# A change to a kernel

A Trainium2 kernel in raw Bass. Each change is traced through the code before it is run; then its result is given, and at the end why.

## The inputs

The reference program's inputs, by name, type and shape:

~~~text
x: float32 [128, 128, 128]
adj: float32 [128, 128]
L0_gnn_edge_bias: float32 [128, 128]
L0_gnn_gate_weight: float32 [128, 1]
L0_gnn_bias_gate: float32 [128, 1]
L0_gnn_out_edge_bias: float32 [128, 128]
L0_gnn_out_gate_weight: float32 [128, 1]
L0_gnn_out_bias_gate: float32 [128, 1]
L0_gnn_loop_gate: float32 [128, 1]
L1_gnn_Wg0: float32 [128, 128]
L1_gnn_bg0: float32 [128]
L1_gnn_Wg1: float32 [128, 128]
L1_gnn_bg1: float32 [128]
L1_gnn_Wih: float32 [4, 512, 128]
L1_gnn_Whh: float32 [4, 512, 128]
L1_gnn_bih: float32 [4, 512]
L1_gnn_bhh: float32 [4, 512]
L2_gnn_W1: float32 [256, 128]
L2_gnn_b1: float32 [256]
L2_gnn_g1: float32 [256]
L2_gnn_be1: float32 [256]
L2_gnn_W2: float32 [128, 256]
L2_gnn_b2: float32 [128]
L2_gnn_g2: float32 [128]
L2_gnn_be2: float32 [128]
L3_gnn_W: float32 [128, 384]
~~~

## The kernel

This version passes the check below. Parts that the changes do not touch are left out, as marked.

~~~python
from contextlib import ExitStack
import concourse.bass as bass
from concourse import mybir
F32 = mybir.dt.float32
ALU = mybir.AluOpType
ACT = mybir.ActivationFunctionType
AX = mybir.AxisListType.X
B, N, D = 128, 128, 128
GB = 4
S = 2
NIT = B // (GB * S)
NG = B // GB
C = GB * N
H1 = 2
NH, HD = 4, 32
EPS = 1e-5
MASKED = -3.0e38
MAXW = 4
GI, GF, GG, GO = range(4)
class Steps:
    def __init__(self, *names):
        self.at = {n: k + 1 for k, n in enumerate(names)}
        self.total = len(names)
    def done(self, it, name):
        return it * self.total + (self.total + self.at[name])
    def done_before(self, it, name):
        return it * self.total + self.at[name]
UNITS = [(1, 0, N, 0, GB // 2), (1, 0, N, GB // 2, GB // 2)]
UNITS += [(p, j, N // p, 0, GB) for p in range(2, MAXW + 1) for j in range(p)]
NU = len(UNITS)
PRE_PE = Steps("gates", "in", "out", "x1t", "xw0", "ax0", "xw1", "ax1")
PRE_DVE = Steps("gates", "in", "acc_in", "out", "acc_out", "y", "stats", "aggr", "x1", "xw0", "xw1")
PRE_ACT = Steps("gates", "loop", "x1t", "h1", "h2")
PRE_POOL = Steps("veps", "rstd")
CELL_PE = Steps(*[f"{u}{x}" for u in range(NU) for x in ("ig", "fo")])
CELL_ACT = Steps(*[f"{u}{x}" for u in range(NU) for x in (("i", "g", "o", "t") if UNITS[u][1] == 0 else ("i", "g", "f", "o", "t"))])
CELL_DVE = Steps(*[f"{u}{x}" for u in range(NU) for x in (("c", "h") if UNITS[u][1] == 0 else ("ig", "fc", "c", "h"))])
POST_PE = Steps("hT", "agg", "w1a", "w1b")
POST_DVE = Steps("y", "stats", "aggr", "x2", "bna", "bnb")
POST_ACT = Steps("agg")
POST_POOL = Steps("veps", "rstd")
KEEP = Steps("keep")
MLP_PE = Steps("w1a", "w1b", "w2")
MLP_ACT = Steps("h0", "h1", "out")
MLP_DVE = Steps("bn")
FILL = {
# ... lines 47 to 57 left out
SHIFT = {"pre": 1, "keep": 0, "post": -1}
IN_PE, IN_ACT = Steps("zt"), Steps("z", "x3")
IN_DVE, IN_POOL = Steps("y", "stats", "aggr"), Steps("veps", "rstd", "mr", "shift")
QKV_PE, QKV_ACT = Steps("x3t", "q", "k", "v"), Steps("x3t", "q", "k", "v")
ATT_PE = Steps("sc0", "sc1", "sc2", "sc3", "pt0", "pt1", "pv0", "pt2", "pv1", "pt3", "pv2", "pv3")
ATT_ACT = Steps("exp0", "exp1", "pt0", "exp2", "pt1", "exp3", "pt2", "pt3")
ATT_DVE = Steps("m0", "max0", "m1", "max1", "m2", "max2", "m3", "max3")
ATT_POOL = Steps("sub0", "sub1", "sub2", "sub3")
SAVE_ACT = Steps("x3k")
OUT_DVE, OUT_POOL, OUT_ACT = Steps("rec", "att", "stats", "aggr"), Steps("y", "veps", "rstd", "mr", "shift"), Steps("out")
def exists(it):
    return not isinstance(it, int) or 0 <= it < NIT
def over(eng, body, ahead=1):
    for it in range(-ahead, 1):
        body(it)
    with eng.Fori(1, NIT - ahead) as it:
        body(it)
    for it in range(NIT - ahead, NIT + 1):
        body(it)
def build(nc, t, out):
    x2_dram = nc.dram_tensor("x2_dram", (N, B, D), F32, kind="Internal").ap()
    with ExitStack() as top:
        def sb(name, shape, ctx=top):
            return ctx.enter_context(nc.sbuf_tensor(name, shape, F32))
        def sem(name, ctx=top):
            return ctx.enter_context(nc.semaphore(name))
        def flat(ap):
            return ap.rearrange("p a b -> p (a b)")
        bank = [top.enter_context(nc.psum_tensor(f"bank{k}", [128, 512], F32)) for k in range(8)]
# ... lines 87 to 92 left out
        w3 = sb("w3", [128, 3 * D])
        mask = sb("mask", [128, 128])
# ... lines 95 to 100 left out
        def settle(eng):
            eng.sem_inc(carrier, 1)
        with ExitStack() as one:
# ... lines 104 to 146 left out
                    def _(sp):
                        for dst, src in loads:
                            sp.dma_start(dst[:], src).then_inc(consts_in, 16)
                        sp.dma_start(gate_b[:, 0:2], t["gate_b"]).then_inc(consts_in, 16)
                        sp.wait_ge(consts_in, 16 * (len(loads) + 1))
                    @block.gpsimd
                    def _(pool):
                        pool.memset(ident[:], 0.0).then_inc(pool_set, 1)
                        pool.memset(minus_half[:], -0.5).then_inc(pool_set, 1)
                        pool.wait_ge(pool_set, 2)
                        pool.affine_select(out=ident[:], in_=ident[:], compare_op=ALU.not_equal, fill=1.0, base=0,
                                           pattern=[[-1, 128]], channel_multiplier=1).then_inc(pool_set, 1)
                        pool.memset(gate_b[:, 2:3], 0.0).then_inc(pool_set, 1)
                        pool.wait_ge(dve_set, 11)
                        pool.tensor_tensor(deg[:, 4:5], deg[:, 3:4], minus_half[:, 0:1], ALU.pow).then_inc(pool_set, 1)
                    @block.vector
                    def _(dve):
                        done = [0]
                        def step(ins):
                            done[0] += 1
                            ins.then_inc(dve_set, 1)
                            dve.wait_ge(dve_set, done[0])
                        dve.wait_ge(consts_in, 16 * (len(loads) + 1))
                        dve.wait_ge(pool_set, 3)
                        step(nc.vector.tensor_scalar(tmp[:], adjT[:], 0.0, None, ALU.is_gt))
                        step(nc.vector.scalar_tensor_tensor(tmp2[:], adjT[:], 0.0, tmp[:], ALU.min, ALU.add))
                        step(nc.vector.tensor_tensor(w_inT[:], tmp2[:], adjT[:], ALU.mult))
                        step(nc.vector.tensor_scalar(tmp[:], adj[:], 0.0, None, ALU.is_gt))
                        step(nc.vector.scalar_tensor_tensor(origin[:], adj[:], 0.0, tmp[:], ALU.min, ALU.add))
                        step(nc.vector.tensor_tensor(w_outT[:], origin[:], adjT[:], ALU.mult))
                        step(nc.vector.tensor_tensor(an[:], adj[:], ident[:], ALU.add))
                        step(nc.vector.reduce_sum(deg[:, 0:1], an[:], AX))
                        step(nc.vector.tensor_tensor(tmp[:], adjT[:], ident[:], ALU.add))
                        step(nc.vector.tensor_tensor(tmp2[:], ident[:], an[:], ALU.mult))
                        nc.vector.reduce_sum(deg[:, 1:2], tmp[:], AX)
                        nc.vector.reduce_sum(deg[:, 2:3], tmp2[:], AX).then_inc(dve_link, 1)
                        dve.wait_ge(dve_link, 1)
                        nc.vector.tensor_tensor(deg[:, 5:6], deg[:, 1:2], deg[:, 2:3], ALU.subtract).then_inc(dve_link, 1)
                        dve.wait_ge(dve_link, 2)
                        step(nc.vector.tensor_tensor(deg[:, 3:4], deg[:, 0:1], deg[:, 5:6], ALU.add))
                        step(nc.vector.tensor_scalar(mask[:], adj[:], 0.0, MASKED, ALU.is_equal, ALU.mult))
                        step(nc.vector.tensor_tensor(b_cell[:], bih[:], bhh[:], ALU.add))
                        dve.wait_ge(pool_set, 5)
                        step(nc.vector.tensor_scalar(tmp[:], ident[:], deg[:, 4:5], None, ALU.mult))
                        dve.wait_ge(pe_set, 1)
                        step(nc.vector.tensor_scalar(a_hatT[:], bank[0][:, 0:128], deg[:, 4:5], None, ALU.mult))
                    @block.tensor
                    def _(pe):
                        pe.wait_ge(dve_set, 14)
                        pe.matmul(bank[0][:, 0:128], an[:], tmp[:], start=True, stop=True).then_inc(pe_set, 1)
# ... lines 197 to 203 left out
            PB = [bank[0], bank[1]]
            QB = [bank[2], bank[3]]
            PT, QT = [tile[0], tile[1]], [tile[2], tile[3]]
            GATE = [[bank[4], bank[5]], [bank[6], bank[7]]]
# ... lines 208 to 225 left out
                def _(sp):
                    for s in range(S):
                        sp.sem_inc(x2_out[s], 16)
                        sp.sem_inc(agg_out[s], 16)
                    def body(it):
                        if exists(it - 1):
                            for s in range(S):
                                sp.wait_ge(post_dve[s], POST_DVE.done(it - 1, "x2"))
                                settle(sp)
                                sp.dma_start(x2_dram[:, group(it - 1, s), :], x2[s][:]).then_inc(x2_out[s], 16)
                                sp.wait_ge(post_act[s], POST_ACT.done(it - 1, "agg"))
                                settle(sp)
                                sp.dma_start(agg_all[:, group(it - 1, s), :], agg[s][:]).then_inc(agg_out[s], 16)
                        if exists(it + 2):
                            for s in range(S):
                                sp.wait_ge(pre_dve[s], PRE_DVE.done_before(it + 2, "y"))
                                settle(sp)
                                sp.wait_ge(pre_pe[s], PRE_PE.done_before(it + 2, "gates"))
                                settle(sp)
                                sp.dma_start(x_t[s][:], t["x_t"][:, group(it + 2, s), :]).then_inc(x_in[s], 16)
                                sp.dma_start(x_f[s][:], t["x_f"][:, group(it + 2, s), :]).then_inc(x_in[s], 16)
                    for it in (-2, -1, 0):
                        body(it)
                    with sp.Fori(1, NIT - 2) as it:
                        body(it)
                    for it in (NIT - 2, NIT - 1, NIT):
                        body(it)
                    for s in range(S):
                        sp.wait_ge(agg_out[s], 16 * NIT + 16)
                        sp.wait_ge(x2_out[s], 16 * NIT + 16)
# ... lines 256 to 346 left out
                    def piece(stage, it, s, name):
                        if stage != "keep":
                            (pre if stage == "pre" else post)(it, s, name)
# ... lines 350 to 510 left out
                    def piece(stage, it, s, name):
                        if stage != "keep":
                            (pre if stage == "pre" else post)(it, s, name)
                    over(dve, body_of(cell, piece))
                @block.gpsimd
                def _(pool):
                    for s in range(S):
                        pool.sem_inc(pre_pool[s], PRE_POOL.total)
                        pool.sem_inc(keep_pool[s], KEEP.total)
                        pool.sem_inc(post_pool[s], POST_POOL.total)
                    def rstd(r, mv, done, steps, it):
                        settle(pool)
                        pool.tensor_scalar(r[:], mv[:, :, 1], EPS, None, ALU.add).then_inc(done, 1)
                        pool.wait_ge(done, steps.done(it, "veps"))
                        pool.tensor_tensor(r[:], r[:], minus_half[:], ALU.pow).then_inc(done, 1)
                    def piece(stage, it, s, name):
                        if stage == "pre" and name == "stats":
                            pool.wait_ge(pre_dve[s], PRE_DVE.done(it, "aggr"))
                            rstd(ln_r[s], ln_mv[s], pre_pool[s], PRE_POOL, it)
                        elif name == "stats":
                            pool.wait_ge(post_dve[s], POST_DVE.done(it, "aggr"))
                            rstd(post_r[s], post_mv[s], post_pool[s], POST_POOL, it)
                        elif name == "keep":
                            pool.wait_ge(post_dve[s], POST_DVE.done_before(it, "y"))
                            settle(pool)
                            pool.wait_ge(pre_dve[s], PRE_DVE.done(it, "x1"))
                            settle(pool)
                            pool.tensor_copy(x1k[s][:], x1[s][:]).then_inc(keep_pool[s], 1)
                    over(pool, body_of(lambda it, s, u, inside: inside(), piece))
# ... lines 540 to 562 left out
        def bn_pool(pool, s_dve, s_pool, n, var, scale):
            pool.wait_ge(s_dve, n)
            pool.tensor_scalar(scale, var, EPS, None, ALU.add).then_inc(s_pool, 1)
            pool.wait_ge(s_pool, 1)
            pool.tensor_tensor(scale, scale, minus_half[:, 0:n], ALU.pow).then_inc(s_pool, 1)
# ... lines 568 to 578 left out
                def _(pool):
                    bn_pool(pool, bn1_dve, bn1_pool, H1, bn1_mv[:, :, 1], bn1_scale[:])
                @block.tensor
                def _(pe):
                    for s in range(S):
                        pe.sem_inc(mlp_pe[s], MLP_PE.total)
                    with pe.Fori(0, NIT) as it:
                        for s in range(S):
                            for h in range(H1):
                                pe.wait_ge(mlp_act[s], MLP_ACT.done_before(it, f"h{h}"))
                                settle(pe)
                                pe.matmul(W1B[s][h][:], w1T[:, h * 128:(h + 1) * 128], cols(it, s), start=True,
                                          stop=True).then_inc(mlp_pe[s], 1)
                        for s in range(S):
                            pe.wait_ge(mlp_act[s], MLP_ACT.done_before(it, "out"))
                            pe.wait_ge(mlp_dve[s], MLP_DVE.done_before(it, "bn"))
                            for h in range(H1):
                                pe.wait_ge(mlp_act[s], MLP_ACT.done(it, f"h{h}"))
                                last = pe.matmul(W2B[s][:], w2T[:, h, :], hid1[s][:, h, :], start=(h == 0),
                                                 stop=(h == H1 - 1))
                            last.then_inc(mlp_pe[s], 1)
                @block.scalar
                def _(act):
                    for s in range(S):
                        act.sem_inc(mlp_act[s], MLP_ACT.total)
                    act.wait_ge(bn1_dve, BN1_DONE)
                    with act.Fori(0, NIT) as it:
                        for s in range(S):
                            for h, name in enumerate(("w1a", "w1b")):
                                act.wait_ge(mlp_pe[s], MLP_PE.done(it, name))
                                act.activation(hid1[s][:, h, :], W1B[s][h][:], ACT.Relu, bias=bn1_shift[:, h:h + 1],
                                               scale=bn1_scale[:, h:h + 1]).then_inc(mlp_act[s], 1)
                        for s in range(S):
                            act.wait_ge(mlp_dve[s], MLP_DVE.done(it, "bn"))
                            settle(act)
                            act.activation(cols(it, s), W2B[s][:].rearrange("p (b n) -> p b n", b=GB),
                                           ACT.Copy).then_inc(mlp_act[s], 1)
                @block.vector
                def _(dve):
                    for s in range(S):
                        dve.sem_inc(mlp_dve[s], MLP_DVE.total)
                    n = bn_dve(dve, bn1_dve, bn1_pool, H1, [bn1_stats[:, h, :, :].rearrange("p a b -> p (a b)") for h in range(H1)],
                               [bn1_mv[:, h, :] for h in range(H1)], bn1_par[:, 0, :], bn1_par[:, 1, :], bn1_par[:, 2, :],
                               bn1_scale[:], bn1_shift[:])
                    assert n == BN1_DONE
                    with dve.Fori(0, NIT) as it:
                        for s in range(S):
                            dve.wait_ge(mlp_pe[s], MLP_PE.done(it, "w2"))
                            settle(dve)
                            dve.bn_stats(bn2_stats[:, bass.ds(it * S + s, 1), :].rearrange("p a b -> p (a b)"),
                                         W2B[s][:]).then_inc(mlp_dve[s], 1)
        with ExitStack() as three:
            def sb3(name, shape):
                return sb(name, shape, three)
            bn2_dve, bn2_pool = sem("bn2_dve", three), sem("bn2_pool", three)
            ones_set = sem("ones_set", three)
            x2_in, out_done = ([sem(f"{n}{s}", three) for s in range(S)] for n in ("x2_in", "out_done"))
            in_pe, in_act, in_dve, in_pool, qkv_pe, qkv_act, att_pe, att_act, att_dve, att_pool, save_act, out_dve, out_pool, out_act = (
                [sem(f"{n}{s}", three) for s in range(S)]
                for n in ("in_pe", "in_act", "in_dve", "in_pool", "qkv_pe", "qkv_act", "att_pe", "att_act", "att_dve",
                          "att_pool", "save_act", "out_dve", "out_pool", "out_act"))
            x2b = [sb3(f"x2b{s}", [128, GB, D]) for s in range(S)]
            z, ya, yc, x3, x3k, x3T, qT, kT, fin = ([sb3(f"{n}{s}", [128, GB, D]) for s in range(S)]
                                                    for n in ("z", "ya", "yc", "x3_", "x3k", "x3T", "qT", "kT", "fin"))
            v = [sb3(f"v{s}", [128, GB, NH, HD + 1]) for s in range(S)]
            pr = [[sb3(f"pr{s}{h}", [128, GB, N]) for h in range(NH)] for s in range(S)]
            prT = [sb3(f"prT{k}", [128, GB, N]) for k in range(2)]
            mx = [sb3(f"mx{s}", [128, NH, GB]) for s in range(S)]
            rec = [sb3(f"rec{s}", [128, GB, NH]) for s in range(S)]
            in_s, out_s = ([sb3(f"{n}{s}", [128, GB, 6]) for s in range(S)] for n in ("in_s", "out_s"))
            in_mv, out_mv = ([sb3(f"{n}{s}", [128, GB, 2]) for s in range(S)] for n in ("in_mv", "out_mv"))
            in_r, out_r, in_mr, out_mr, in_sh, out_sh = ([sb3(f"{n}{s}", [128, GB]) for s in range(S)]
                                                         for n in ("in_r", "out_r", "in_mr", "out_mr", "in_sh", "out_sh"))
            PTB = [tile[0], tile[1]]
            OB = [bank[6 + k][:, 0:2 * NH * (HD + 1)].rearrange("p (b h e) -> p b h e", b=2, h=NH) for k in range(2)]
            SB, ST = bank[2:6], tile[2:6]
            X3T_T, Q_B, K_B, V_B, Z_T = 0, 1, 2, 1, 0
            BN2_DONE = 1 + 5
            SCALE = float(1.0 / HD ** 0.5)
            def group3(it, s):
                return bass.ds(it * (S * GB) + s * GB, GB)
            def shift(it, s, n):
                return it + (s + n) // S, (s + n) % S
            def halves(slot):
                def body(it):
                    for s in range(S):
                        for h in range(NH):
                            slot(it, s, h)
                return body
            def each(it, s, n, piece, *args):
                jt, js = shift(it, s, n)
                if exists(jt):
                    piece(jt, js, *args)
            def head(it, s, h, lag, piece):
                n = (h - lag) // NH
                each(it, s, n, piece, (h - lag) % NH)
            with nc.Block() as block:
                @block.sync
                def _(sp):
                    for s in range(S):
                        sp.sem_inc(out_done[s], 16)
                    def load(it, s):
                        sp.wait_ge(in_dve[s], IN_DVE.done_before(it, "y"))
                        settle(sp)
                        sp.dma_start(x2b[s][:], x2_dram[:, group3(it, s), :]).then_inc(x2_in[s], 16)
                    def store(it, s):
                        sp.wait_ge(out_act[s], OUT_ACT.done(it, "out"))
                        settle(sp)
                        sp.dma_start(out[:, group3(it, s), :], fin[s][:]).then_inc(out_done[s], 16)
                    def body(it):
                        for s in range(S):
                            each(it, s, 4, load)
                            each(it, s, -2, store)
                    over(sp, body, 2)
                    for s in range(S):
                        sp.wait_ge(out_done[s], 16 * NIT + 16)
                @block.gpsimd
                def _(pool):
                    for sems, steps in ((in_pool, IN_POOL), (att_pool, ATT_POOL), (out_pool, OUT_POOL)):
                        for s in range(S):
                            pool.sem_inc(sems[s], steps.total)
                    for s in range(S):
                        pool.memset(v[s][:, :, :, HD:HD + 1], 1.0).then_inc(ones_set, 1)
                    bn_pool(pool, bn2_dve, bn2_pool, 1, bn2_mv[:, 1:2], bn2_scale[:])
                    def scale_shift(r, mr, sh, mv, done, steps, it):
                        settle(pool)
                        pool.tensor_scalar(r[:], mv[:, :, 1], EPS, None, ALU.add).then_inc(done, 1)
                        pool.wait_ge(done, steps.done(it, "veps"))
                        pool.tensor_tensor(r[:], r[:], minus_half[:], ALU.pow).then_inc(done, 1)
                        pool.wait_ge(done, steps.done(it, "rstd"))
                        pool.tensor_tensor(mr[:], r[:], mv[:, :, 0], ALU.mult).then_inc(done, 1)
                        pool.wait_ge(done, steps.done(it, "mr"))
                        settle(pool)
                        pool.tensor_scalar(sh[:], mr[:], -1.0, None, ALU.mult).then_inc(done, 1)
                    def sub(it, s, h):
                        pool.wait_ge(att_dve[s], ATT_DVE.done(it, f"max{h}"))
                        pool.tensor_tensor(pr[s][h][:], pr[s][h][:], mx[s][:, h, :].unsqueeze(2).broadcast_to([128, GB, N]),
                                           ALU.subtract).then_inc(att_pool[s], 1)
                    def in_norm(it, s):
                        pool.wait_ge(in_act[s], IN_ACT.done_before(it, "x3"))
                        pool.wait_ge(in_dve[s], IN_DVE.done(it, "aggr"))
                        scale_shift(in_r[s], in_mr[s], in_sh[s], in_mv[s], in_pool[s], IN_POOL, it)
                    def residual(it, s):
                        pool.wait_ge(save_act[s], SAVE_ACT.done(it, "x3k"))
                        pool.wait_ge(out_dve[s], OUT_DVE.done(it, "att"))
                        pool.tensor_tensor(yc[s][:], yc[s][:], x3k[s][:], ALU.add).then_inc(out_pool[s], 1)
                    def last_norm(it, s):
                        pool.wait_ge(out_act[s], OUT_ACT.done_before(it, "out"))
                        pool.wait_ge(out_dve[s], OUT_DVE.done(it, "aggr"))
                        scale_shift(out_r[s], out_mr[s], out_sh[s], out_mv[s], out_pool[s], OUT_POOL, it)
                    def slot(it, s, h):
                        if h == 3:
                            each(it, s, -1, residual)
                        each(it, s, 0, sub, h)
                        if h == 0:
                            each(it, s, 2, in_norm)
                        if h == 1:
                            each(it, s, -2, last_norm)
                    over(pool, halves(slot), 2)
                @block.tensor
                def _(pe):
# ... lines 740 to 742 left out
                    def turn_tile(dst, src):
                        for b in range(GB):
                            last = pe.transpose(dst[:, b, :], src[:, b, :], ident[:])
                        return last
                    def other(it, s, sems, steps, name):
                        if s:
                            pe.wait_ge(sems[0], steps.done(it, name))
                        else:
                            pe.wait_ge(sems[1], steps.done_before(it, name))
                    def zt(it, s):
                        pe.wait_ge(qkv_act[s], QKV_ACT.done_before(it, "x3t"))
                        other(it, s, in_dve, IN_DVE, "y")
                        pe.wait_ge(in_act[s], IN_ACT.done(it, "z"))
                        turn_tile(ST[Z_T], z[s]).then_inc(in_pe[s], 1)
                    def x3t(it, s):
                        if isinstance(it, int) and (it, s) == (0, 0):
                            pe.wait_ge(in_dve[1], IN_DVE.done(it, "y"))
                        other(it, s, att_dve, ATT_DVE, "m0")
                        pe.wait_ge(in_act[s], IN_ACT.done(it, "x3"))
                        turn_tile(ST[X3T_T], x3[s]).then_inc(qkv_pe[s], 1)
                    def q(it, s):
                        other(it, s, att_dve, ATT_DVE, "m1")
                        pe.wait_ge(qkv_act[s], QKV_ACT.done(it, "x3t"))
                        pe.matmul(SB[Q_B][:], w3[:, 0:D], flat(x3T[s][:]), start=True, stop=True).then_inc(qkv_pe[s], 1)
                    def k(it, s):
                        other(it, s, att_dve, ATT_DVE, "m2")
                        pe.matmul(SB[K_B][:], w3[:, D:2 * D], flat(x3T[s][:]), start=True, stop=True).then_inc(qkv_pe[s], 1)
                    def vee(it, s):
                        pe.wait_ge(qkv_act[s], QKV_ACT.done(it, "q"))
                        for b in range(GB):
                            last = pe.matmul(ST[V_B][:, b, :], x3T[s][:, b, :], w3[:, 2 * D:3 * D], start=True, stop=True)
                        last.then_inc(qkv_pe[s], 1)
                    def scores(it, s):
                        pe.wait_ge(qkv_act[s], QKV_ACT.done(it, "v"))
                        if exists(it + 1):
                            pe.wait_ge(in_dve[s], IN_DVE.done(it + 1, "y"))
                        other(it, s, att_dve, ATT_DVE, "m3")
                        for b in range(GB):
                            for h in range(NH):
                                ins = pe.matmul(ST[h][:, b, :], qT[s][h * HD:(h + 1) * HD, b, :],
                                                kT[s][h * HD:(h + 1) * HD, b, :], start=True, stop=True)
                                if b == GB - 1:
                                    ins.then_inc(att_pe[s], 1)
                    def turn(it, s, h):
                        if h < 2:
                            other(it, s, att_act, ATT_ACT, f"pt{h + 2}")
                        pe.wait_ge(att_act[s], ATT_ACT.done(it, f"exp{h}"))
                        turn_tile(PTB[h % 2], pr[s][h]).then_inc(att_pe[s], 1)
                    def values(it, s, h):
                        if h == 0:
                            other(it, s, out_dve, OUT_DVE, "att")
                            pe.wait_ge(qkv_act[s], QKV_ACT.done(it, "v"))
                        pe.wait_ge(att_act[s], ATT_ACT.done(it, f"pt{h}"))
                        for b in range(GB):
                            last = pe.matmul(OB[b // 2][:, b % 2, h, :], prT[h % 2][:, b, :], v[s][:, b, h, :],
                                             start=True, stop=True)
                        last.then_inc(att_pe[s], 1)
                    def slot(it, s, h):
                        if h == 0:
                            each(it, s, 0, scores)
                        if h == 1:
                            each(it, s, 1, x3t)
                        if h == 2:
                            each(it, s, 1, q)
                            each(it, s, 3, zt)
                        if h == 3:
                            each(it, s, 1, k)
                            each(it, s, 1, vee)
                        head(it, s, h, 2, turn)
                        head(it, s, h, 3, values)
                    pe.wait_ge(ones_set, S)
                    over(pe, halves(slot), 2)
                @block.scalar
                def _(act):
                    for sems, steps in ((in_act, IN_ACT), (qkv_act, QKV_ACT), (att_act, ATT_ACT), (save_act, SAVE_ACT),
                                        (out_act, OUT_ACT)):
                        for s in range(S):
                            act.sem_inc(sems[s], steps.total)
                    act.wait_ge(bn2_dve, BN2_DONE)
                    def norm(dst, src, r, sh):
                        for b in range(GB):
                            last = act.activation(dst[:, b, :], src[:, b, :], ACT.Identity, bias=sh[:, b:b + 1],
                                                  scale=r[:, b:b + 1])
                        return last
                    def batch_norm(it, s):
                        act.wait_ge(in_pe[s], IN_PE.done_before(it, "zt"))
                        settle(act)
                        act.activation(z[s][:], agg_all[:, group3(it, s), :], ACT.Identity, bias=bn2_shift[:, 0:1],
# ... lines 831 to 837 left out
                    def keep(it, s):
                        act.wait_ge(out_pool[s], OUT_POOL.done_before(it, "y"))
                        act.wait_ge(in_act[s], IN_ACT.done(it, "x3"))
                        act.activation(x3k[s][:], x3[s][:], ACT.Copy).then_inc(save_act[s], 1)
                    def copy(it, s, name, dst, src):
                        act.wait_ge(qkv_pe[s], QKV_PE.done(it, name))
                        act.activation(dst, src, ACT.Copy).then_inc(qkv_act[s], 1)
                    def x3t(it, s):
                        copy(it, s, "x3t", x3T[s][:], ST[X3T_T])
                    def q(it, s):
                        copy(it, s, "q", qT[s][:], ST[Q_B])
                    def k(it, s):
                        copy(it, s, "k", kT[s][:], ST[K_B])
                    def vee(it, s):
                        copy(it, s, "v", v[s][:, :, :, 0:HD], ST[V_B].rearrange("p b (h e) -> p b h e", h=NH))
                    def exp(it, s, h):
                        act.wait_ge(att_pool[s], ATT_POOL.done(it, f"sub{h}"))
                        act.activation(pr[s][h][:], pr[s][h][:], ACT.Exp).then_inc(att_act[s], 1)
                    def turned(it, s, h):
                        act.wait_ge(att_pe[s], ATT_PE.done(it, f"pt{h}"))
                        act.activation(prT[h % 2][:], PTB[h % 2], ACT.Copy).then_inc(att_act[s], 1)
                    def last_norm(it, s):
                        act.wait_ge(out_pool[s], OUT_POOL.done(it, "shift"))
                        act.wait_ge(out_done[s], it * 16 + 16)
                        settle(act)
                        norm(fin[s], yc[s], out_r[s], out_sh[s]).then_inc(out_act[s], 1)
                    def slot(it, s, h):
                        if h == 3:
                            each(it, s, 1, k)
                            each(it, s, 1, vee)
                        head(it, s, h, 1, exp)
                        if h < 3:
                            each(it, s, 1, (None, x3t, q)[h]) if h else None
                        head(it, s, h, 2, turned)
                        if h == 0:
                            each(it, s, 3, batch_norm)
                            each(it, s, 0, keep)
                        if h == 2:
                            each(it, s, 2, in_norm)
                        if h == 3:
                            each(it, s, -2, last_norm)
                    over(act, halves(slot), 2)
                @block.vector
                def _(dve):
# ... lines 882 to 887 left out
                    def norm_stats(it, y, st, mv, done, steps):
                        settle(dve)
                        for b in range(GB):
                            last = dve.bn_stats(st[:, b, :], y[:, b, :])
                        last.then_inc(done, 1)
                        dve.wait_ge(done, steps.done(it, "stats"))
                        settle(dve)
                        for b in range(GB):
                            last = dve.bn_aggr(mv[:, b, :], st[:, b, :])
                        last.then_inc(done, 1)
                    def residual(it, s):
                        dve.wait_ge(in_act[s], IN_ACT.done_before(it, "x3"))
                        dve.wait_ge(x2_in[s], it * 16 + 16)
                        dve.wait_ge(in_pe[s], IN_PE.done(it, "zt"))
                        dve.tensor_tensor(ya[s][:], ST[Z_T], x2b[s][:], ALU.add).then_inc(in_dve[s], 1)
                    def in_stats(it, s):
                        dve.wait_ge(in_dve[s], IN_DVE.done(it, "y"))
                        norm_stats(it, ya[s], in_s[s], in_mv[s], in_dve[s], IN_DVE)
                    def mask_max(it, s, h):
                        dve.wait_ge(att_pe[s], ATT_PE.done(it, f"sc{h}"))
                        dve.scalar_tensor_tensor(pr[s][h][:], ST[h], SCALE, mask[:].unsqueeze(1).broadcast_to([128, GB, N]),
                                                 ALU.mult, ALU.add).then_inc(att_dve[s], 1)
                        dve.wait_ge(att_dve[s], ATT_DVE.done(it, f"m{h}"))
                        dve.reduce_max(mx[s][:, h, :], pr[s][h][:], AX).then_inc(att_dve[s], 1)
                    def over_sums(it, s):
                        dve.wait_ge(att_pe[s], ATT_PE.done(it, "pv3"))
                        settle(dve)
                        for k in range(2):
# ... lines 916 to 924 left out
                    def out_stats(it, s):
                        dve.wait_ge(out_pool[s], OUT_POOL.done(it, "y"))
                        norm_stats(it, yc[s], out_s[s], out_mv[s], out_dve[s], OUT_DVE)
                    def slot(it, s, h):
                        if h == 3:
                            each(it, s, 3, residual)
                        each(it, s, 0, mask_max, h)
                        if h == 0:
                            each(it, s, 2, in_stats)
                        if h == 1:
                            each(it, s, -2, out_stats)
                        if h == 2:
                            each(it, s, -1, over_sums)
                    over(dve, halves(slot), 2)
def kernel(**inputs):
# ... lines 940 to 944 left out
    def gates_last(b):
        return b.reshape(MAXW, 4, 128).transpose(2, 0, 1).reshape(128, MAXW * 4)
# ... lines 947 to 962 left out
    t = {k: nc.dram_tensor(f"in_{k}", arrays[f"in_{k}"].shape, F32, kind="ExternalInput").ap() for k in lay}
    out = nc.dram_tensor("out_dram", (N, B, D), F32, kind="ExternalOutput").ap()
# ... lines 965 to 968 left out
~~~

## The check

Each version is built for the chip and then run in the instruction-level simulator with its race detector on. The run must end, and the outputs must be finite and agree with the reference within bounds. A version can fail by a data race, a semaphore race, a deadlock, NaN or inf, wrong values, a read of memory that it has not written, or a refusal by the build. The simulator fills memory that was never written with NaN and refuses most reads of bytes that still belong to an earlier tile.

## Change 1, to the kernel above

~~~diff
--- before.py
+++ after.py
@@ -58,8 +58,8 @@
 SHIFT = {"pre": 1, "keep": 0, "post": -1}
 IN_PE, IN_ACT = Steps("zt"), Steps("z", "x3")
 IN_DVE, IN_POOL = Steps("y", "stats", "aggr"), Steps("veps", "rstd", "mr", "shift")
-QKV_PE, QKV_ACT = Steps("x3t", "q", "k", "v"), Steps("x3t", "q", "k", "v")
-ATT_PE = Steps("sc0", "sc1", "sc2", "sc3", "pt0", "pt1", "pv0", "pt2", "pv1", "pt3", "pv2", "pv3")
+QKV_PE, QKV_ACT = Steps("x3t", "k", "q", "v"), Steps("x3t", "k", "q", "v")
+ATT_PE = Steps("sc0", "sc1", "sc2", "pt0", "sc3", "pt1", "pv0", "pt2", "pv1", "pt3", "pv2", "pv3")
 ATT_ACT = Steps("exp0", "exp1", "pt0", "exp2", "pt1", "exp3", "pt2", "pt3")
 ATT_DVE = Steps("m0", "max0", "m1", "max1", "m2", "max2", "m3", "max3")
 ATT_POOL = Steps("sub0", "sub1", "sub2", "sub3")
@@ -631,19 +631,20 @@
             def sb3(name, shape):
                 return sb(name, shape, three)
             bn2_dve, bn2_pool = sem("bn2_dve", three), sem("bn2_pool", three)
-            ones_set = sem("ones_set", three)
+            fixed_set = sem("fixed_set", three)
             x2_in, out_done = ([sem(f"{n}{s}", three) for s in range(S)] for n in ("x2_in", "out_done"))
             in_pe, in_act, in_dve, in_pool, qkv_pe, qkv_act, att_pe, att_act, att_dve, att_pool, save_act, out_dve, out_pool, out_act = (
                 [sem(f"{n}{s}", three) for s in range(S)]
                 for n in ("in_pe", "in_act", "in_dve", "in_pool", "qkv_pe", "qkv_act", "att_pe", "att_act", "att_dve",
                           "att_pool", "save_act", "out_dve", "out_pool", "out_act"))
             x2b = [sb3(f"x2b{s}", [128, GB, D]) for s in range(S)]
-            z, ya, yc, x3, x3k, x3T, qT, kT, fin = ([sb3(f"{n}{s}", [128, GB, D]) for s in range(S)]
-                                                    for n in ("z", "ya", "yc", "x3_", "x3k", "x3T", "qT", "kT", "fin"))
+            z, ya, yc, x3, x3k, x3T, qT, fin = ([sb3(f"{n}{s}", [128, GB, D]) for s in range(S)]
+                                                    for n in ("z", "ya", "yc", "x3_", "x3k", "x3T", "qT", "fin"))
+            kH = [sb3(f"kH{s}", [128, GB, NH, N]) for s in range(S)]
             v = [sb3(f"v{s}", [128, GB, NH, HD + 1]) for s in range(S)]
-            pr = [[sb3(f"pr{s}{h}", [128, GB, N]) for h in range(NH)] for s in range(S)]
-            prT = [sb3(f"prT{k}", [128, GB, N]) for k in range(2)]
-            mx = [sb3(f"mx{s}", [128, NH, GB]) for s in range(S)]
+            pr = [[sb3(f"pr{s}{b}", [128, NH, N]) for b in range(GB)] for s in range(S)]
+            prT = [sb3(f"prT{k}", [128, NH, N]) for k in range(2)]
+            mx = [sb3(f"mx{s}", [128, GB, NH]) for s in range(S)]
             rec = [sb3(f"rec{s}", [128, GB, NH]) for s in range(S)]
             in_s, out_s = ([sb3(f"{n}{s}", [128, GB, 6]) for s in range(S)] for n in ("in_s", "out_s"))
             in_mv, out_mv = ([sb3(f"{n}{s}", [128, GB, 2]) for s in range(S)] for n in ("in_mv", "out_mv"))
@@ -652,7 +653,7 @@
             PTB = [tile[0], tile[1]]
             OB = [bank[6 + k][:, 0:2 * NH * (HD + 1)].rearrange("p (b h e) -> p b h e", b=2, h=NH) for k in range(2)]
             SB, ST = bank[2:6], tile[2:6]
-            X3T_T, Q_B, K_B, V_B, Z_T = 0, 1, 2, 1, 0
+            X3T_T, K_B, Q_B, V_B, Z_T = 3, 0, 1, 1, 2
             BN2_DONE = 1 + 5
             SCALE = float(1.0 / HD ** 0.5)
             def group3(it, s):
@@ -662,16 +663,16 @@
             def halves(slot):
                 def body(it):
                     for s in range(S):
-                        for h in range(NH):
-                            slot(it, s, h)
+                        for b in range(GB):
+                            slot(it, s, b)
                 return body
             def each(it, s, n, piece, *args):
                 jt, js = shift(it, s, n)
                 if exists(jt):
                     piece(jt, js, *args)
-            def head(it, s, h, lag, piece):
-                n = (h - lag) // NH
-                each(it, s, n, piece, (h - lag) % NH)
+            def graph(it, s, b, lag, piece):
+                n = (b - lag) // GB
+                each(it, s, n, piece, (b - lag) % GB)
             with nc.Block() as block:
                 @block.sync
                 def _(sp):
@@ -698,7 +699,8 @@
                         for s in range(S):
                             pool.sem_inc(sems[s], steps.total)
                     for s in range(S):
-                        pool.memset(v[s][:, :, :, HD:HD + 1], 1.0).then_inc(ones_set, 1)
+                        pool.memset(v[s][:, :, :, HD:HD + 1], 1.0).then_inc(fixed_set, 1)
+                        pool.memset(kH[s][:], 0.0).then_inc(fixed_set, 1)
                     bn_pool(pool, bn2_dve, bn2_pool, 1, bn2_mv[:, 1:2], bn2_scale[:])
                     def scale_shift(r, mr, sh, mv, done, steps, it):
                         settle(pool)
@@ -710,9 +712,9 @@
                         pool.wait_ge(done, steps.done(it, "mr"))
                         settle(pool)
                         pool.tensor_scalar(sh[:], mr[:], -1.0, None, ALU.mult).then_inc(done, 1)
-                    def sub(it, s, h):
-                        pool.wait_ge(att_dve[s], ATT_DVE.done(it, f"max{h}"))
-                        pool.tensor_tensor(pr[s][h][:], pr[s][h][:], mx[s][:, h, :].unsqueeze(2).broadcast_to([128, GB, N]),
+                    def sub(it, s, b):
+                        pool.wait_ge(att_dve[s], ATT_DVE.done(it, f"max{b}"))
+                        pool.tensor_tensor(pr[s][b][:], pr[s][b][:], mx[s][:, b, :].unsqueeze(2).broadcast_to([128, NH, N]),
                                            ALU.subtract).then_inc(att_pool[s], 1)
                     def in_norm(it, s):
                         pool.wait_ge(in_act[s], IN_ACT.done_before(it, "x3"))
@@ -726,13 +728,13 @@
                         pool.wait_ge(out_act[s], OUT_ACT.done_before(it, "out"))
                         pool.wait_ge(out_dve[s], OUT_DVE.done(it, "aggr"))
                         scale_shift(out_r[s], out_mr[s], out_sh[s], out_mv[s], out_pool[s], OUT_POOL, it)
-                    def slot(it, s, h):
-                        if h == 3:
+                    def slot(it, s, b):
+                        if b == 3:
                             each(it, s, -1, residual)
-                        each(it, s, 0, sub, h)
-                        if h == 0:
+                        each(it, s, 0, sub, b)
+                        if b == 0:
                             each(it, s, 2, in_norm)
-                        if h == 1:
+                        if b == 1:
                             each(it, s, -2, last_norm)
                     over(pool, halves(slot), 2)
                 @block.tensor
@@ -750,67 +752,67 @@
                         else:
                             pe.wait_ge(sems[1], steps.done_before(it, name))
                     def zt(it, s):
-                        pe.wait_ge(qkv_act[s], QKV_ACT.done_before(it, "x3t"))
                         other(it, s, in_dve, IN_DVE, "y")
+                        if not isinstance(it, int) or S * it + s >= 3:
+                            jt, js = shift(it, s, -3)
+                            pe.wait_ge(att_dve[js], ATT_DVE.done(jt, "m2"))
                         pe.wait_ge(in_act[s], IN_ACT.done(it, "z"))
                         turn_tile(ST[Z_T], z[s]).then_inc(in_pe[s], 1)
                     def x3t(it, s):
-                        if isinstance(it, int) and (it, s) == (0, 0):
-                            pe.wait_ge(in_dve[1], IN_DVE.done(it, "y"))
-                        other(it, s, att_dve, ATT_DVE, "m0")
+                        other(it, s, att_dve, ATT_DVE, "m3")
+                        other(it, s, qkv_act, QKV_ACT, "x3t")
                         pe.wait_ge(in_act[s], IN_ACT.done(it, "x3"))
                         turn_tile(ST[X3T_T], x3[s]).then_inc(qkv_pe[s], 1)
+                    def k(it, s):
+                        other(it, s, att_dve, ATT_DVE, "m0")
+                        pe.wait_ge(qkv_act[s], QKV_ACT.done(it, "x3t"))
+                        pe.matmul(SB[K_B][:], w3[:, D:2 * D], flat(x3T[s][:]), start=True, stop=True).then_inc(qkv_pe[s], 1)
                     def q(it, s):
                         other(it, s, att_dve, ATT_DVE, "m1")
-                        pe.wait_ge(qkv_act[s], QKV_ACT.done(it, "x3t"))
                         pe.matmul(SB[Q_B][:], w3[:, 0:D], flat(x3T[s][:]), start=True, stop=True).then_inc(qkv_pe[s], 1)
-                    def k(it, s):
-                        other(it, s, att_dve, ATT_DVE, "m2")
-                        pe.matmul(SB[K_B][:], w3[:, D:2 * D], flat(x3T[s][:]), start=True, stop=True).then_inc(qkv_pe[s], 1)
                     def vee(it, s):
                         pe.wait_ge(qkv_act[s], QKV_ACT.done(it, "q"))
                         for b in range(GB):
                             last = pe.matmul(ST[V_B][:, b, :], x3T[s][:, b, :], w3[:, 2 * D:3 * D], start=True, stop=True)
                         last.then_inc(qkv_pe[s], 1)
-                    def scores(it, s):
-                        pe.wait_ge(qkv_act[s], QKV_ACT.done(it, "v"))
-                        if exists(it + 1):
+                    def scores(it, s, b):
+                        if b == 0:
+                            pe.wait_ge(qkv_act[s], QKV_ACT.done(it, "q"))
+                        if b == 1:
+                            pe.wait_ge(qkv_act[s], QKV_ACT.done(it, "v"))
+                        if b == 2 and exists(it + 1):
                             pe.wait_ge(in_dve[s], IN_DVE.done(it + 1, "y"))
-                        other(it, s, att_dve, ATT_DVE, "m3")
-                        for b in range(GB):
-                            for h in range(NH):
-                                ins = pe.matmul(ST[h][:, b, :], qT[s][h * HD:(h + 1) * HD, b, :],
-                                                kT[s][h * HD:(h + 1) * HD, b, :], start=True, stop=True)
-                                if b == GB - 1:
-                                    ins.then_inc(att_pe[s], 1)
-                    def turn(it, s, h):
-                        if h < 2:
-                            other(it, s, att_act, ATT_ACT, f"pt{h + 2}")
-                        pe.wait_ge(att_act[s], ATT_ACT.done(it, f"exp{h}"))
-                        turn_tile(PTB[h % 2], pr[s][h]).then_inc(att_pe[s], 1)
-                    def values(it, s, h):
-                        if h == 0:
+                        if b == 3:
+                            jt, js = shift(it, s, 1)
+                            if exists(jt):
+                                pe.wait_ge(qkv_act[js], QKV_ACT.done(jt, "x3t"))
+                            other(it, s, att_dve, ATT_DVE, "m3")
+                        pe.matmul(SB[b][:], qT[s][:, b, :], flat(kH[s][:, b]), start=True, stop=True).then_inc(att_pe[s], 1)
+                    def turn(it, s, b):
+                        if b < 2:
+                            other(it, s, att_act, ATT_ACT, f"pt{b + 2}")
+                        pe.wait_ge(att_act[s], ATT_ACT.done(it, f"exp{b}"))
+                        turn_tile(PTB[b % 2], pr[s][b]).then_inc(att_pe[s], 1)
+                    def values(it, s, b):
+                        if b == 0:
                             other(it, s, out_dve, OUT_DVE, "att")
                             pe.wait_ge(qkv_act[s], QKV_ACT.done(it, "v"))
-                        pe.wait_ge(att_act[s], ATT_ACT.done(it, f"pt{h}"))
-                        for b in range(GB):
-                            last = pe.matmul(OB[b // 2][:, b % 2, h, :], prT[h % 2][:, b, :], v[s][:, b, h, :],
+                        pe.wait_ge(att_act[s], ATT_ACT.done(it, f"pt{b}"))
+                        for h in range(NH):
+                            last = pe.matmul(OB[b // 2][:, b % 2, h, :], prT[b % 2][:, h, :], v[s][:, b, h, :],
                                              start=True, stop=True)
                         last.then_inc(att_pe[s], 1)
-                    def slot(it, s, h):
-                        if h == 0:
-                            each(it, s, 0, scores)
-                        if h == 1:
-                            each(it, s, 1, x3t)
-                        if h == 2:
-                            each(it, s, 1, q)
+                    def slot(it, s, b):
+                        if b == 0:
+                            each(it, s, 0, scores, 0)
+                        if b == 3:
                             each(it, s, 3, zt)
-                        if h == 3:
-                            each(it, s, 1, k)
-                            each(it, s, 1, vee)
-                        head(it, s, h, 2, turn)
-                        head(it, s, h, 3, values)
-                    pe.wait_ge(ones_set, S)
+                        each(it, s, 1, (x3t, k, q, vee)[b])
+                        graph(it, s, b, 2, turn)
+                        if b < 3:
+                            each(it, s, 0, scores, b + 1)
+                        graph(it, s, b, 3, values)
+                    pe.wait_ge(fixed_set, 2 * S)
                     over(pe, halves(slot), 2)
                 @block.scalar
                 def _(act):
@@ -819,6 +821,7 @@
                         for s in range(S):
                             act.sem_inc(sems[s], steps.total)
                     act.wait_ge(bn2_dve, BN2_DONE)
+                    act.wait_ge(fixed_set, 2 * S)
                     def norm(dst, src, r, sh):
                         for b in range(GB):
                             last = act.activation(dst[:, b, :], src[:, b, :], ACT.Identity, bias=sh[:, b:b + 1],
@@ -844,37 +847,37 @@
                         act.activation(dst, src, ACT.Copy).then_inc(qkv_act[s], 1)
                     def x3t(it, s):
                         copy(it, s, "x3t", x3T[s][:], ST[X3T_T])
+                    def k(it, s):
+                        act.wait_ge(qkv_pe[s], QKV_PE.done(it, "k"))
+                        for h in range(NH):
+                            rows = slice(h * HD, (h + 1) * HD)
+                            last = act.activation(kH[s][rows, :, h, :], ST[K_B][rows], ACT.Copy)
+                        last.then_inc(qkv_act[s], 1)
                     def q(it, s):
                         copy(it, s, "q", qT[s][:], ST[Q_B])
-                    def k(it, s):
-                        copy(it, s, "k", kT[s][:], ST[K_B])
                     def vee(it, s):
                         copy(it, s, "v", v[s][:, :, :, 0:HD], ST[V_B].rearrange("p b (h e) -> p b h e", h=NH))
-                    def exp(it, s, h):
-                        act.wait_ge(att_pool[s], ATT_POOL.done(it, f"sub{h}"))
-                        act.activation(pr[s][h][:], pr[s][h][:], ACT.Exp).then_inc(att_act[s], 1)
-                    def turned(it, s, h):
-                        act.wait_ge(att_pe[s], ATT_PE.done(it, f"pt{h}"))
-                        act.activation(prT[h % 2][:], PTB[h % 2], ACT.Copy).then_inc(att_act[s], 1)
+                    def exp(it, s, b):
+                        act.wait_ge(att_pool[s], ATT_POOL.done(it, f"sub{b}"))
+                        act.activation(pr[s][b][:], pr[s][b][:], ACT.Exp).then_inc(att_act[s], 1)
+                    def turned(it, s, b):
+                        act.wait_ge(att_pe[s], ATT_PE.done(it, f"pt{b}"))
+                        act.activation(prT[b % 2][:], PTB[b % 2], ACT.Copy).then_inc(att_act[s], 1)
                     def last_norm(it, s):
                         act.wait_ge(out_pool[s], OUT_POOL.done(it, "shift"))
                         act.wait_ge(out_done[s], it * 16 + 16)
                         settle(act)
                         norm(fin[s], yc[s], out_r[s], out_sh[s]).then_inc(out_act[s], 1)
-                    def slot(it, s, h):
-                        if h == 3:
-                            each(it, s, 1, k)
-                            each(it, s, 1, vee)
-                        head(it, s, h, 1, exp)
-                        if h < 3:
-                            each(it, s, 1, (None, x3t, q)[h]) if h else None
-                        head(it, s, h, 2, turned)
-                        if h == 0:
+                    def slot(it, s, b):
+                        graph(it, s, b, 1, exp)
+                        each(it, s, 1, (x3t, k, q, vee)[b])
+                        graph(it, s, b, 2, turned)
+                        if b == 0:
                             each(it, s, 3, batch_norm)
                             each(it, s, 0, keep)
-                        if h == 2:
+                        if b == 2:
                             each(it, s, 2, in_norm)
-                        if h == 3:
+                        if b == 3:
                             each(it, s, -2, last_norm)
                     over(act, halves(slot), 2)
                 @block.vector
@@ -903,12 +906,12 @@
                     def in_stats(it, s):
                         dve.wait_ge(in_dve[s], IN_DVE.done(it, "y"))
                         norm_stats(it, ya[s], in_s[s], in_mv[s], in_dve[s], IN_DVE)
-                    def mask_max(it, s, h):
-                        dve.wait_ge(att_pe[s], ATT_PE.done(it, f"sc{h}"))
-                        dve.scalar_tensor_tensor(pr[s][h][:], ST[h], SCALE, mask[:].unsqueeze(1).broadcast_to([128, GB, N]),
+                    def mask_max(it, s, b):
+                        dve.wait_ge(att_pe[s], ATT_PE.done(it, f"sc{b}"))
+                        dve.scalar_tensor_tensor(pr[s][b][:], ST[b], SCALE, mask[:].unsqueeze(1).broadcast_to([128, NH, N]),
                                                  ALU.mult, ALU.add).then_inc(att_dve[s], 1)
-                        dve.wait_ge(att_dve[s], ATT_DVE.done(it, f"m{h}"))
-                        dve.reduce_max(mx[s][:, h, :], pr[s][h][:], AX).then_inc(att_dve[s], 1)
+                        dve.wait_ge(att_dve[s], ATT_DVE.done(it, f"m{b}"))
+                        dve.reduce_max(mx[s][:, b, :], pr[s][b][:], AX).then_inc(att_dve[s], 1)
                     def over_sums(it, s):
                         dve.wait_ge(att_pe[s], ATT_PE.done(it, "pv3"))
                         settle(dve)
@@ -925,15 +928,15 @@
                     def out_stats(it, s):
                         dve.wait_ge(out_pool[s], OUT_POOL.done(it, "y"))
                         norm_stats(it, yc[s], out_s[s], out_mv[s], out_dve[s], OUT_DVE)
-                    def slot(it, s, h):
-                        if h == 3:
+                    def slot(it, s, b):
+                        each(it, s, 0, mask_max, b)
+                        if b == 3:
                             each(it, s, 3, residual)
-                        each(it, s, 0, mask_max, h)
-                        if h == 0:
+                        if b == 0:
                             each(it, s, 2, in_stats)
-                        if h == 1:
+                        if b == 1:
                             each(it, s, -2, out_stats)
-                        if h == 2:
+                        if b == 2:
                             each(it, s, -1, over_sums)
                     over(dve, halves(slot), 2)
 def kernel(**inputs):
~~~

### Trace

1. Hunks in order.
   - `QKV_PE`, `QKV_ACT`: k moves before q. `ATT_PE`: `pt0` moves before `sc3`.
   - `ones_set` becomes `fixed_set`. `kT` goes and `kH[s]` [128, GB, NH, N] comes. `pr`, `prT`, `mx` are now indexed by graph.
   - Banks: `X3T_T, K_B, Q_B, V_B, Z_T = 3, 0, 1, 1, 2` (indices into `SB`/`ST`, banks 2 to 5).
   - `halves` walks b, and `head` becomes `graph`.
   - Pool: `memset` of `kH`, and `sub` per graph.
   - PE: `zt`, `x3t`, `k`, `q`, `scores`, `turn`, `values`, `slot` with new waits and a new order.
   - ACT: a wait on `fixed_set`, `k` as four partial copies, a new `slot`.
   - DVE: `mask_max` per graph, and `residual` after it.

2. Step lists against PE order. With n = S*it + s, slot n issues:
   - b=0: sc0(n), x3t(n+1), pt2(n-1), sc1(n), pv1(n-1).
   - b=1: k(n+1), pt3(n-1), sc2(n), pv2(n-1).
   - b=2: q(n+1), pt0(n), sc3(n), pv3(n-1).
   - b=3: zt(n+3), vee(n+1), pt1(n), pv0(n).

   Per group this is sc0, sc1, sc2, pt0, sc3, pt1, pv0, pt2, pv1, pt3, pv2, pv3, which equals `ATT_PE`. The order x3t, k, q, v equals `QKV_PE`.

3. ACT order in slot n is exp3(n-1), x3t(n+1), pt2(n-1); then exp0(n), k(n+1), pt3(n-1); then exp1, q, pt0; then exp2, v, pt1. Per group this gives exp0, exp1, pt0, exp2, pt1, exp3, pt2, pt3, equal to `ATT_ACT`. DVE still alternates m and max. The counts agree with the lists.

4. `kH`. Who writes the blocks off the diagonal? `pool.memset(kH[s][:], 0.0).then_inc(fixed_set, 1)` does. With the `v` memset that gives 2 increments per s, so 4, and both PE and ACT wait for `2 * S` = 4. ACT's earlier wait on `bn2_dve` depends on the Pool's `bn_pool`, which comes after the memsets on Pool, so it forms no cycle with them. The row slices start at 0, 32, 64, 96 in both operands, and ACT may read PSUM and write SBUF. Closed.

5. Score shape. `qT[s][:, b, :]` is [128, 128] and `flat(kH[s][:, b])` is [128, 512]. The output is 512 fp32, exactly one 2 KiB bank, the limit the Trainium skill's PSUM page states for one matmul. Row block h of `kH` is nonzero only under head h, so the full-depth product gives that head's score. `ST[b]` as [128, NH, N] agrees with `pr`, with the broadcast mask and with `mx[s][:, b, :]`.

6. Space. `kH` takes 8 KiB a partition for each s and `kT` gave back 2 KiB each, so growth is 12 KiB. The printed phase-three buffers come to about 64 KiB; the top-level ones are partly left out, so the total cannot be formed.

7. Banks 0 and 1. k(n+1) in bank 0 needs m0(n): `other(it, s, att_dve, ATT_DVE, "m0")` on the group before n+1, whose sc0(n) was issued at b=0, earlier. q(n+1) in bank 1 needs m1(n), with sc1(n) issued earlier in slot n. vee(n+1) waits for the q copy. sc0(n+1) waits for "q", which follows "k" on ACT, and sc1(n+1) waits for "v". Every such wait names work whose PE producer stands earlier in program order.

8. Bank 2. zt(n+3) at b=3 waits `ATT_DVE.done(jt, "m2")` with `shift(it, s, -3)`, thus m2(n). sc2(n) was issued at b=1. It also waits for y(n+2), which DVE's `residual` issues in slot n-1. sc2(n) waits for y(n+2) through `in_dve[s]` at it+1. The order is sound, and dropping the old "x3t" wait from `zt` fits the move of X3T to bank 3.

9. Bank 3. It holds x3t(n+1) at b=0 and then sc3(n) at b=2. The reuse needs m3(n-1) before x3t(n+1), and the x3t(n+1) copy before sc3(n). The second is present: `pe.wait_ge(qkv_act[js], QKV_ACT.done(jt, "x3t"))`. Which group does the first wait name?

10. `x3t` says `other(it, s, att_dve, ATT_DVE, "m3")`, and `slot` calls it through `each(it, s, 1, (x3t, k, q, vee)[b])`, so its own group is already n+1. `other` goes back one group: for s=1 `pe.wait_ge(sems[0], steps.done(it, name))`, for s=0 `sems[1]` with `done_before`. The named group is n, so the wait is for m3(n), not m3(n-1).

11. By hand, with the preset `total` that the `done` formula presumes (8 for `ATT_DVE`; the DVE's preset lines are left out).
    - Slot n=-1, b=0: x3t(0,0) waits `att_dve[1] >= done_before(0, "m3")` = 7, met by the preset.
    - Slot n=0, b=0: sc0(0,0) is issued. Then x3t(0,1) waits `att_dve[0] >= done(0, "m3")` = 8 + 7 = 15.
    - DVE does `mask_max(0,0,0)` on sc0, raising `att_dve[0]` to 10. `mask_max(0,0,1)` then waits for sc1, `att_pe[0] >= 12 + 2 = 14`, and only sc0 has been issued, at 13.

12. Can anything else supply the rest of the 15? In the printed code only `mask_max` increments `att_dve`. m3(0,0) needs sc3(0,0), `att_pe[0] >= 17`, issued at b=2 of the same slot, behind x3t(0,1) in the same PE program. sc1(0,0) is behind it too. Tensor instructions stay in program order; the pull-ahead that the Trainium skill's TensorE page describes is for LDWEIGHTS only, and a wait on the PE stream holds the later matmuls. So PE waits for DVE, and DVE waits for PE.

13. Could the old placement explain the line? Before, all sc0 to sc3 of group n were issued at h=0 and x3t(n+1) followed at h=1 on "m0", so naming group n was safe. Now the scores are spread over the slot while `other` still points at n. A middle trip behaves alike: x3t(it,1) waits for m3(it,0) before sc3(it,0) is issued.

14. Remaining places. `turn(n,b)` for b<2 waits on the previous group's pt2 or pt3, issued by ACT at b=0 and b=1, earlier. `kH[s]` is rewritten by k(n+1) after `QKV_PE` "k", which stands behind sc3(n-1) on the in-order PE. Nothing printed fails before slot 0.

15. Weighing. The cycle of step 11 holds on every schedule and comes at the first real attention slot, before any output is stored. No earlier race or illegal operand was found. The expected result is a deadlock: PE at x3t(0,1) on `att_dve[0]`, DVE at `mask_max(0,0,1)` on `att_pe[0]`.

Verdict before the run: it deadlocks (chance of passing: 3 in 100).

### Result

The version deadlocked.

~~~text
DeadlockException: Deadlock detected!
simulate(): machine quiescent with 16 timeline(s) still parked — deadlock:
  core 0 I-3277: parked on SemWait { wait: SyncWait { sync_type: semaphore, id: 156, ant_name: Some("in_dve1"), wait_mode: sem_ge_imm, wait_value: Some(7), wait_reg: None }, receive_overhead_ns: 0 }
  core 0 I-3404: parked on SemWait { wait: SyncWait { sync_type: semaphore, id: 167, ant_name: Some("att_dve0"), wait_mode: sem_ge_imm, wait_value: Some(12), wait_reg: None }, receive_overhead_ns: 35 }
  core 0 I-3737: parked on SemWait { wait: SyncWait { sync_type: semaphore, id: 167, ant_name: Some("att_dve0"), wait_mode: sem_ge_imm, wait_value: Some(15), wait_reg: None }, receive_overhead_ns: 12 }
  core 0 I-4456: parked on SemWait { wait: SyncWait { sync_type: semaphore, id: 160, ant_name: Some("qkv_pe1"), wait_mode: sem_ge_imm, wait_value: Some(5), wait_reg: None }, receive_overhead_ns: 8 }
  core 0 I-4968: parked on SemWait { wait: SyncWait { sync_type: semaphore, id: 163, ant_name: Some("att_pe0"), wait_mode: sem_ge_imm, wait_value: Some(14), wait_reg: None }, receive_overhead_ns: 7 }
[cut]
~~~

## Trying a fix

Steps 10 to 12 found it: `att_dve0` 15 is the PE at x3t(0,1), `att_pe0` 14 the DVE at sc1, `att_dve0` 12 the Pool and `qkv_pe1` 5 the ACT behind them. Bank 3 needs m3 of two groups back, which has the same s. The message is cut.

~~~diff
--- before.py
+++ after.py
@@ -760,5 +760,5 @@
                         turn_tile(ST[Z_T], z[s]).then_inc(in_pe[s], 1)
                     def x3t(it, s):
-                        other(it, s, att_dve, ATT_DVE, "m3")
+                        pe.wait_ge(att_dve[s], ATT_DVE.done_before(it, "m3"))
                         other(it, s, qkv_act, QKV_ACT, "x3t")
                         pe.wait_ge(in_act[s], IN_ACT.done(it, "x3"))
~~~

x3t(n+1) now waits for m3(n-1), whose sc3(n-1) the PE issued one slot earlier; the presets meet it for groups 0 and 1. sc3(n) still waits for the x3t(n+1) copy. In the last slot, pt2(n-1) orders m2(n-1) before sc2(n). No other printed wait closes a cycle, and no count or space changes. The left-out lines and values never reached before are the remaining risk. Chance of passing: 90 in 100.

The patched version passed the check.

The run confirms that the patched order ends with right values and no race in the simulator; it was not run on a chip. The patch cures the fault: x3t now waits for the last reader of bank 3 before it, and the layout by graph stays. It gives up nothing of the change. The "m3" wait in `scores` at b == 3 is now already covered where a next group exists, and is harmless.

## Why change 1 failed

The rule comes from the code: an in-order engine must not wait for work that depends on its own later instructions. Before the change, all four scores of a group stood in the PE stream ahead of the next x3t, so `other` could safely name that group. A chip would hang too: the Trainium skill's page on debugging hangs lists unsatisfiable semaphore waits as a cause (not run).

The trace in hindsight. Steps 10 to 12 decided it; 15, 14 and 13 recount correctly. Step 6 is false: "The printed phase-three buffers come to about 64 KiB". With `kH` they total 78,912 bytes, about 77 KiB; about 65 KiB is the size before the change. Its growth of 12 KiB is right. Step 11 presumed DVE's preset of 8, whose lines are left out; the parked wait at 15 fits it, since x3t(0,0) with its wait at 7 was passed. The first result settles that the build accepted the program and its space, and that the simulator reached attention. The patched version passed with one wait changed, so no second fault that the check finds lay behind the first.

To carry over. When a change spreads one group's matmuls over a slot and moves another piece between them, recompute which group each helper such as `other` names, and check that the awaited result does not need an instruction issued later on the same engine, directly or through other engines.
